# A change to a kernel

A Trainium2 kernel in raw Bass for eight cores. Each change is traced through the code before it is run; then its result is given, and at the end why.

## The inputs

From the reference program:

~~~python
kernel_name = 'mk_seq_preln_d1_jaxref_1024_0ae786'
def setup_inputs(seed: int = 0):
    np.random.seed(seed)
    _w = jnp.asarray
    def _L0_attn_setup():
        import jax, jax.numpy as jnp
        import numpy as np
        DIMS = 1024
        STATE = 2 * DIMS
        EPS = 1e-08
        def _rmsnorm(v, scale):
            d = v.shape[-1]
            n = jnp.sqrt(jnp.sum(v * v, axis=-1, keepdims=True)) * d ** (-0.5)
            return scale * v / (n + EPS)
        key = jax.random.key(seed)
        ks = jax.random.split(key, 5)
        x = jax.random.normal(ks[0], (4, 2048, DIMS), dtype=jnp.float32)
        ls_scale = jnp.ones((DIMS // 2,), dtype=jnp.float32)
        rs_scale = jnp.ones((DIMS // 2,), dtype=jnp.float32)
        split_scale = jnp.full((DIMS,), 0.1, dtype=jnp.float32)
        sk = (1.0 / DIMS) ** 0.5
        Wk = jax.random.uniform(ks[1], (DIMS, STATE), jnp.float32, -sk, sk)
        Wugg = jax.random.uniform(ks[2], (DIMS, 3 * STATE), jnp.float32, -sk, sk)
        so = (1.0 / STATE) ** 0.5
        Wout = jax.random.uniform(ks[3], (STATE, DIMS), jnp.float32, -so, so)
        return {'x': x, 'ls_scale': ls_scale, 'rs_scale': rs_scale, 'split_scale': split_scale, 'Wk': Wk, 'Wugg': Wugg, 'Wout': Wout}
    _L0_attn_in = _L0_attn_setup()
    def _L0_ffn_setup():
        import jax, jax.numpy as jnp
        import numpy as np
        D_MODEL, D_FF, N_EXPERTS, TOP_K = (1024, 4096, 4, 2)
        B, S = (4, 2048)
        key = jax.random.key(seed)
        ks = jax.random.split(key, 7)
        s_r = 1.0 / np.sqrt(D_MODEL)
        s_f = 1.0 / np.sqrt(D_FF)
        return {'x': jax.random.normal(ks[0], (B, S, D_MODEL), dtype=jnp.float32), 'Wr': jax.random.uniform(ks[1], (D_MODEL, N_EXPERTS), jnp.float32, -s_r, s_r), 'br': jnp.zeros((N_EXPERTS,), jnp.float32), 'W1': jax.random.uniform(ks[2], (N_EXPERTS, D_MODEL, D_FF), jnp.float32, -s_r, s_r), 'b1': jax.random.uniform(ks[3], (N_EXPERTS, D_FF), jnp.float32, -s_r, s_r), 'W2': jax.random.uniform(ks[4], (N_EXPERTS, D_FF, D_MODEL), jnp.float32, -s_f, s_f), 'b2': jax.random.uniform(ks[5], (N_EXPERTS, D_MODEL), jnp.float32, -s_f, s_f)}
    _L0_ffn_in = _L0_ffn_setup()
    _d = {
        "L0_attn_x": _L0_attn_in["x"],
        "L0_attn_ls_scale": _L0_attn_in["ls_scale"],
        "L0_attn_rs_scale": _L0_attn_in["rs_scale"],
        "L0_attn_split_scale": _L0_attn_in["split_scale"],
        "L0_attn_Wk": _L0_attn_in["Wk"],
        "L0_attn_Wugg": _L0_attn_in["Wugg"],
        "L0_attn_Wout": _L0_attn_in["Wout"],
        "L0_ffn_Wr": _L0_ffn_in["Wr"],
        "L0_ffn_br": _L0_ffn_in["br"],
        "L0_ffn_W1": _L0_ffn_in["W1"],
        "L0_ffn_b1": _L0_ffn_in["b1"],
        "L0_ffn_W2": _L0_ffn_in["W2"],
        "L0_ffn_b2": _L0_ffn_in["b2"],
    }
    _x0 = _d["L0_attn_x"]
    _d["L0_attn_x"] = jax.random.normal(jax.random.fold_in(jax.random.key(seed), 1), (8, 4096, 1024), dtype=_x0.dtype)
    del _x0
    return _d
~~~

## The kernel

This version passes the check below. Parts that the changes do not touch are left out, as marked.

~~~python
import contextlib
import numpy as np
import concourse.bass as bass
import concourse.mybir as mybir
from concourse.bass_utils import run_bass_kernel_spmd
F32 = mybir.dt.float32
BF16 = mybir.dt.bfloat16
I32 = mybir.dt.int32
AF = mybir.ActivationFunctionType
ALU = mybir.AluOpType
AX = mybir.AxisListType
D = 1024
S = 4096
# ... lines 14 to 16 left out
T = 512
MT = 4
KC = 8
NCH = S // T
NT = S // 128
JF = 32
# ... lines 23 to 25 left out
         + [(1, c, j) for c in range(NCH) for j in range(8, 16)])
UNIT = {u: i for i, u in enumerate(UNITS)}
# ... lines 28 to 39 stand in the diff
GOFF = [4 + 4 * NF + sum(GS[:k]) for k in range(NG)]
P0 = [{"E": 0, "F": 4 + 4 * k, "G": GOFF[min(k, NG - 1)]}[kind] for kind, k in ORDER]
NTL = 4 + 4 * NF + sum(GS)
TC = [sum(PT[:b]) for b in range(NP + 1)]
CAP = 6144
NSLOT = NE * CAP
PAD = S
R = 12
SLOT = (8, 9, 10, 11, 0, 1, 2, 3, 4, 5, 6, 7)
LN_EPS = 1e-5
# ... lines 50 to 60 stand in the diff
    def wait(self):
        if self.at is not None:
            self.eng.wait_ge(self.sem[self.at], self.n[self.at])
    def inc(self, instr, name):
        instr.then_inc(self.sem[name], 1)
        self.n[name] = self.n.get(name, 0) + 1
        self.at = name
def gate_value(i, w):
# ... lines 69 to 74 stand in the diff
    if i == 1:
        return [(1, 0), (1, 1)]
# ... lines 77 to 79 left out
        return [(i // 8 + 1, i % 8 - 1)]
    return []
def pos_bank(c):
    return 6 if c < NCH - 2 else 4 + c - (NCH - 2)
# ... lines 84 to 90 stand in the diff
    return 6 + f % 2 if b == 0 else 4 * ((b + 1) % 2) + f
def build_program():
# ... lines 93 to 107 left out
    sW1 = nc.dram_tensor("sW1", [NE, 8, 128, KC, 512], BF16, kind="Internal").ap()
# ... lines 109 to 121 left out
    with contextlib.ExitStack() as stack:
        E = stack.enter_context
        idb = E(nc.sbuf_tensor("idb", [128, 128], BF16))
        tri = E(nc.sbuf_tensor("tri", [128, 128], BF16))
        ones = E(nc.sbuf_tensor("ones", [128, 128], BF16))
        sc_sb = E(nc.sbuf_tensor("sc_sb", [128, KC], F32))
# ... lines 128 to 148 left out
        aa = E(nc.sbuf_tensor("aa", [128, NT], F32))
        bb = E(nc.sbuf_tensor("bb", [128, NT], F32))
        bn2 = E(nc.sbuf_tensor("bn2", [128, 2, 2, 6], F32))
        mv2 = E(nc.sbuf_tensor("mv2", [128, NT, 2], F32))
        ve = E(nc.sbuf_tensor("ve", [128, NT], F32))
        r2 = E(nc.sbuf_tensor("r2", [128, NT], F32))
        nb2 = E(nc.sbuf_tensor("nb2", [128, NT], F32))
        lraw = E(nc.sbuf_tensor("lraw", [128, NT, 3], F32))
# ... lines 157 to 159 left out
        d2 = E(nc.sbuf_tensor("d2", [128, MT], F32))
# ... lines 161 to 164 left out
        rc = E(nc.sbuf_tensor("rc", [128, NE], F32))
        cmb = E(nc.sbuf_tensor("cmb", [128, 2, NE], BF16))
# ... lines 167 to 172 stand in the diff
        kmax = E(nc.sbuf_tensor("kmax", [128, 1], F32))
        oh = E(nc.sbuf_tensor("oh", [128, NE], F32))
# ... lines 175 to 196 left out
        xnT = phase_a.enter_context(nc.sbuf_tensor("xnT", [128, 2, KC, T], BF16))
# ... lines 198 to 213 left out
        lsrs = early.enter_context(nc.sbuf_tensor("lsrs", [128, 2, KC], F32))
# ... lines 215 to 228 left out
        pb = [E(nc.psum_tensor(f"pb{i}", [128, 512], F32)) for i in range(8)]
        pbb = [pb[i][:].bitcast(BF16) for i in range(8)]
        sem = {n: E(nc.semaphore(n)) for n in SEMS}
# ... lines 232 to 238 left out
        def wait_piece_used(eng, n):
            b, i = n // 16, n % 16
            if i < 8:
                eng.wait_ge(sem["p_1"], JF * b + 4 * i + 4)
            else:
# ... lines 244 to 246 left out
                else:
                    eng.wait_ge(sem["p_2"], 2 * TC[b] + (h + 1) * PT[b])
        def sync_program(sp):
            def load_x(c):
                b = c % 2
                if c >= 2:
                    sp.wait_ge(sem["v_x1"], c - 1)
# ... lines 254 to 260 stand in the diff
                sp.wait_ge(sem["p_a"], 4 * ((LAST0[c + 6] if c < 2 else UNIT[(1, c - 2, 15)]) + 1))
                if c < 2:
                    sp.wait_ge(sem[f"st_xn{c % 2}"], 64)
                sp.dma_start(out=xnT[:, c % 2].rearrange("p k t -> p (k t)"),
                             in_=sxn[c].rearrange("p k t -> p (k t)")).then_inc(sem[f"l_xn{c % 2}"], 16)
            def store_outs(c):
                sp.wait_ge(sem["v_o"], LAST0[c] + 1)
                sp.dma_start(out=souts[c].rearrange("p m j t -> p (m j t)"),
                             in_=ost[:, c % 2].rearrange("p m j t -> p (m j t)")).then_inc(sem[f"st_o{c % 2}"], 16)
            def load_xr(t):
                if t >= 4:
                    sp.wait_ge(sem["v_dot"], t - 3)
                    sp.wait_ge(sem["a_hi"], t - 3)
                    sp.wait_ge(sem[f"st_y{t % 4}"], 16 * (t // 4))
                sp.dma_start(out=xr[:, t % 4, :], in_=x_t[t]).then_inc(sem[f"l_xr{t % 4}"], 16)
            def load_om(t):
                c = t // MT
                if t >= 3:
                    sp.wait_ge(sem["p_o"], t - 2)
# ... lines 280 to 286 stand in the diff
            load_x(2)
            store_xnT(0)
            load_x(3)
            store_xnT(1)
            sp.wait_ge(sem["v_set"], 15)
# ... lines 292 to 297 left out
            for c in range(2, NCH):
# ... lines 299 to 302 left out
                if c == NCH - 1:
                    sp.wait_ge(sem["v_x1"], NCH)
                    sp.wait_ge(sem["p_t1"], 4 * NCH)
# ... lines 306 to 312 left out
            sp.wait_ge(sem["v_wrd"], 1)
# ... lines 314 to 318 left out
            def load_b1(b, e):
                sp.dma_start(out=b1c[:, b % 2, :], in_=b1s[:, e * JF:(e + 1) * JF]).then_inc(sem[f"l_b1{b % 2}"], 16)
# ... lines 321 to 323 left out
            def load_piece(b, i, e):
                n = 16 * b + i
                if n >= R:
                    wait_piece_used(sp, n - R)
                src = sW1[e, i] if i < 8 else sW2[e, i - 8]
                sp.dma_start(out=wa[:, SLOT[n % R], :], in_=src.rearrange("p k c -> p (k c)")
                             ).then_inc(sem[f"l_r{n % R}"], 16)
# ... lines 331 to 341 left out
            with sp.register("e0") as r:
                for c in range(1, NCH):
                    if c + 1 < NCH:
                        load_xnT(c + 1)
                    for m in range(MT):
# ... lines 347 to 349 left out
                        if c == NCH - 1 and m == 0:
                            sp.wait_ge(sem["v_s0"], 1)
# ... lines 352 to 363 left out
                sp.wait_ge(sem["p_o"], NT)
                sp.wait_ge(sem["v_dot"], NT)
                first_pieces(r, 8, 16)
            for b in range(1, NP):
                sp.wait_ge(sem["v_sch"], 1 if b == 1 else 2)
                if b >= 2:
                    sp.wait_ge(sem["a_ge"], JF * (b - 1))
                    sp.wait_ge(sem["v_b2"], TC[b - 1])
                with sp.register(f"e{b}") as r:
                    sp.reg_load(r, schi[0:1, PS[b]:PS[b] + 1])
                    for e in range(NE):
                        with sp.If_eq(r, e):
# ... lines 376 to 381 stand in the diff
            own = Own(gp, sem)
            row_end = gp.to_reg(S - 1)
            half_end = gp.to_reg(S // 2 - 1)
            slot_end = gp.to_reg(NSLOT - 1)
            def wstrip(w, lo, n):
                return wk_p[:, :, lo:lo + n] if w == 0 else wugg_p[:, :, {1: 1, 2: 0, 3: 2}[w], lo:lo + n]
            def load_strip(r, jq, w):
                gp.dma_start(out=wa[:, 4 * r + w, :].rearrange("p (k c) -> p k c", k=KC),
                             in_=wstrip(w, 512 * jq, 512)).then_inc(sem[f"l_w{r}{w}"], 16)
            def load_half(h, w):
                gp.dma_start(out=wa[:, w, :].rearrange("p (k c) -> p k c", k=KC)[:, :, 256 * h:256 * h + 256],
                             in_=wstrip(w, 256 * h, 256)).then_inc(sem[f"l_wh{w}" if h == 0 else f"l_w0{w}"], 16)
            def ln1_roots(c):
                gp.wait_ge(sem["v_s1"], c + 1)
                own.inc(gp.tensor_tensor(yy[:], vv[:], half[:, 0:12], ALU.pow), "g_s1")
                own.inc(gp.tensor_tensor(rr[:], vv[:, 8:12], half[:, 12:16], ALU.pow), "g_own")
                own.wait()
                q = slice(4 * c, 4 * c + 4)
                own.inc(gp.tensor_scalar(aa[:, q], rr[:], 1.0, None, ALU.add), "g_own")
                own.inc(gp.tensor_tensor(bb[:, q], nm[:, q], rr[:], ALU.mult), "g_ab")
                own.wait()
            def ln2_roots(t):
                gp.wait_ge(sem["v_var"], t + 1)
                own.inc(gp.tensor_scalar(ve[:, t:t + 1], mv2[:, t, 1:2], LN_EPS, None, ALU.add), "g_own")
# ... lines 406 to 408 left out
                own.inc(gp.tensor_scalar(nb2[:, t:t + 1], mv2[:, t, 0:1], r2[:, t:t + 1], -1.0, ALU.mult, ALU.mult),
                        "g_r2")
# ... lines 411 to 417 stand in the diff
                    gp.indirect_dma_start(
                        out=stab, out_offset=bass.IndirectOffsetOnAxis(ap=sidx[:, c, k, m:m + 1], axis=0),
                        in_=tabr[:, c, k, m, :], in_offset=None,
                        bounds_check=slot_end, oob_is_err=False).then_inc(sem["st_ta" if c < 4 else "st_tb"], 16)
            def gather_tab(b):
                for n in range(P0[b], P0[b] + PT[b]):
# ... lines 424 to 430 stand in the diff
                    gp.indirect_dma_start(
                        out=xg[b % 2][:, m, :], out_offset=None, in_=sxn2[0:S // 2] if b == 0 else sxn2,
                        in_offset=bass.IndirectOffsetOnAxis(ap=gidx[:, P0[b] + m:P0[b] + m + 1], axis=0),
                        bounds_check=half_end if b == 0 else row_end, oob_is_err=False).then_inc(sem[f"l_xg{b % 2}"], 16)
            def scatter_y(b):
                if b == 0:
                    for i in range(4):
# ... lines 438 to 443 stand in the diff
                        out=y_out, out_offset=bass.IndirectOffsetOnAxis(ap=tabc[:, P0[b] + m, 0:1], axis=0),
                        in_=acc[b % 2][:, m, :], in_offset=None,
                        bounds_check=row_end, oob_is_err=False, compute_op=ALU.add).then_inc(sem["st_sc"], 16)
            def iota(ap, pattern, channel):
                gp.iota(ap, pattern=pattern, base=0, channel_multiplier=channel,
                        allow_small_or_imprecise_dtypes=True).then_inc(sem["g_iota"], 1)
            iota(iii[:], [[-1, 128]], 1)
# ... lines 451 to 459 stand in the diff
            iota(bio[:], [[1, NF]], 0)
# ... lines 461 to 469 stand in the diff
            for c in range(NCH):
                for k in range(2):
                    gp.iota(tabr[:, c, k, :, 0], pattern=[[128, MT]], base=512 * c, channel_multiplier=1
                            ).then_inc(sem["g_iota"], 1)
            n_conv = 0
            for i in range(G1):
                if early_chunk(i) and i % 8 == 3:
                    ln1_roots(early_chunk(i))
                if 8 <= i < 12:
                    gp.wait_ge(sem["v_o"], i + 1)
                    load_strip(2, 2, i - 8)
                if i == LAST0[7] - 4:
# ... lines 482 to 488 stand in the diff
            gp.wait_ge(sem["p_a"], 4 * G1)
# ... lines 490 to 492 left out
            for c in range(NCH):
                for k in range(8):
# ... lines 495 to 501 left out
                    if c == 6 and k == 1:
                        gp.wait_ge(sem["v_s0"], 1)
                        gp.wait_ge(sem["st_ta"], 16 * 8 * 4)
                        gather_tab(0)
# ... lines 506 to 509 left out
                    if k in CASTS1[c]:
                        gp.wait_ge(sem["v_o"], i + 1)
# ... lines 512 to 514 left out
            for t in range(NT - 5, NT):
# ... lines 516 to 519 left out
            gp.wait_ge(sem["v_sch"], 1)
            gp.wait_ge(sem["st_tb"], 16 * 8 * 4)
            gather_tab(1)
            for i in range(2):
                gp.wait_ge(sem[f"st_h{i}"], 16 * NT // 2)
            gather_x(1)
            gp.wait_ge(sem["v_sch"], 2)
            gather_tab(2)
            gp.wait_ge(sem["p_o"], NT)
            for b in range(NP):
# ... lines 530 to 537 stand in the diff
                        n_conv += 1
                scatter_y(b)
            gp.wait_ge(sem["st_sc"], 16 * TC[NP])
        def vector_program(dv):
            own = Own(dv, sem)
            def op(instr, name="v_own", wait=True):
                own.inc(instr, name)
                if wait:
                    own.wait()
            dv.wait_ge(sem["g_iota"], 1)
            op(dv.tensor_single_scalar(idb[:], iii[:], 0.0, ALU.is_equal), "v_set", wait=False)
            op(dv.memset(carry[:, :, 0:1], 1.0), "v_set", wait=False)
            op(dv.memset(carry[:, :, 1:2], 0.0), "v_set", wait=False)
            def set_up():
                dv.wait_ge(sem["g_iota"], 7)
                op(dv.tensor_single_scalar(idf[:], iii[:], 0.0, ALU.is_equal), "v_set", wait=False)
                op(dv.tensor_single_scalar(tri[:], iii[:], 0.0, ALU.is_lt), "v_set", wait=False)
                op(dv.memset(ones[:], 1.0), "v_set", wait=False)
                op(dv.memset(cmb[:, 0, :], 0.0), "v_set", wait=False)
                op(dv.memset(lg[:, :, 0:1], 0.0), "v_set", wait=False)
                op(dv.memset(oh[:], 0.0), "v_set", wait=False)
                op(dv.tensor_single_scalar(cmpm[:, :, 0, :], edif[:, :, 0, :], 0.0, ALU.is_gt), "v_set", wait=False)
                op(dv.tensor_single_scalar(cmpm[:, :, 1, :], edif[:, :, 1, :], 0.0, ALU.is_lt), "v_set", wait=False)
                op(dv.memset(tini[:, :, 0:1], PAD), "v_set", wait=False)
                op(dv.memset(tini[:, :, 1:2], 0), "v_set", wait=False)
                dv.wait_ge(sem["l_br"], 16)
                op(dv.tensor_scalar(brd[:], brb[:, 1:4], brb[:, 0:1], None, ALU.subtract), "v_set")
            def ln1_stats(c, m):
                dv.wait_ge(sem[f"l_x{4 * (c % 2) + m}"], 16 * (c // 2 + 1))
# ... lines 567 to 581 left out
                op(dv.tensor_scalar(vv[:, 8:12], st4[:, 0, :], 0.5, LN_EPS, ALU.mult, ALU.add), "v_s1")
# ... lines 583 to 587 left out
            def ln1_apply(c, m):
                if c >= 2:
                    dv.wait_ge(sem["p_t1"], 4 * (c - 1))
                for h in range(2):
# ... lines 592 to 594 left out
                    op(dv.tensor_scalar(xn1[:, c % 2, m, h * 512:(h + 1) * 512],
                                        xl[:, c % 2, m, h * 512:(h + 1) * 512],
                                        nm[:, 4 * c + m:4 * c + m + 1], g8[:, m, h:h + 1],
                                        ALU.add, ALU.mult), name, wait=False)
            def scan(i):
# ... lines 600 to 603 left out
                dv.wait_ge(sem["a_g"], gate_value(i, 1))
                op(dv.tensor_mul(ut[:, b, :], bank[:, 0:512], ut[:, b, :]), "v_u")
# ... lines 606 to 610 left out
                dv.wait_ge(sem["a_g"], gate_value(i, 3))
# ... lines 612 to 618 left out
                op(dv.scalar_tensor_tensor(ost[:, c % 2, :, j % 8, :],
                                           kh[:, b, 1, 1:T + 1].rearrange("p (m t) -> p m t", m=MT),
                                           -1.0, gob[:, b, :].rearrange("p (m t) -> p m t", m=MT),
                                           ALU.mult, ALU.mult), "v_o", wait=False)
            def router_columns():
                dv.wait_ge(sem["l_wr"], 16)
                wr = xr[:].rearrange("p m d -> p (m d)").rearrange("p (d e) -> p d e", e=NE)
                for e in range(1, NE):
                    op(dv.tensor_sub(wrd[:, e - 1, :], wr[:, :, e], wr[:, :, 0]),
                       "v_wrd" if e == NE - 1 else "v_own", wait=False)
            def ln2_stats(t):
                m, (b0, b1) = t % 4, out_banks(t)
                dv.wait_ge(sem["a_base"], t + 1)
                dv.wait_ge(sem["p_o"], t + 1)
                op(dv.tensor_add(xr[:, m, 0:512], xr[:, m, 0:512], pb[b0][:, 0:512]), wait=False)
                op(dv.tensor_add(xr[:, m, 512:1024], xr[:, m, 512:1024], pb[b1][:, 0:512]), "v_add")
# ... lines 635 to 642 left out
            def route_masks(c):
# ... lines 644 to 663 left out
                op(dv.tensor_add(cmb[:, (c + 1) % 2, :], cmb[:, c % 2, :], rc[:]), "v_mk", wait=False)
                op(dv.reduce_sum(l2[:], sel[:, 0], axis=AX.X))
                if c >= 1:
                    dv.wait_ge(sem["a_w"], 2 * c)
                op(dv.tensor_sub(d2[:], l2[:], mx[:]), "v_d2")
# ... lines 669 to 686 left out
            def schedule_full():
                op(dv.scalar_tensor_tensor(nrem[:], oh[:], -512.0, cnt[:, 1, :], ALU.mult, ALU.add))
                op(dv.scalar_tensor_tensor(st_e[:], oh[:], 512.0, eoff[:, 0, :], ALU.mult, ALU.add), wait=False)
# ... lines 690 to 707 left out
            def schedule_ends():
# ... lines 709 to 712 left out
                op(dv.scalar_tensor_tensor(nrem[:], tk[:], -512.0, nrem[:], ALU.mult, ALU.add), wait=False)
                op(dv.scalar_tensor_tensor(st_e[:], tk[:], 512.0, st_e[:], ALU.mult, ALU.add))
                op(dv.tensor_tensor(ktg[:], nrem[:].unsqueeze(2).broadcast_to([128, NE, 12]), kt1[:], ALU.is_gt))
                op(dv.reduce_sum(kk[:], ktg[:], axis=AX.X))
                op(dv.scalar_tensor_tensor(kk[:], kk[:], 4.0, eio[:], ALU.mult, ALU.add))
                for s, n in enumerate(GS):
# ... lines 719 to 721 left out
                    op(dv.scalar_tensor_tensor(ejk[:], ohg[:], 1.0, eio[:], ALU.mult, ALU.mult,
                                               accum_out=esl[:, 1 + f:2 + f]))
                    op(dv.scalar_tensor_tensor(ejk[:], ohg[:], 1.0, st_e[:], ALU.mult, ALU.mult,
                                               accum_out=sl[:, f:f + 1]))
                    op(dv.scalar_tensor_tensor(st_e[:], ohg[:], 128.0 * n, st_e[:], ALU.mult, ALU.add), wait=False)
                    op(dv.scalar_tensor_tensor(kk[:], ohg[:], -4.0 * n, kk[:], ALU.mult, ALU.add))
                    op(dv.tensor_max(kk[:], kk[:], eio[:]), wait=False)
# ... lines 729 to 737 stand in the diff
                kc = KC // t
                bank = pbb[t2_bank(b, f)]
                dv.wait_ge(sem["p_x"], TC[b] + f + 1)
                op(dv.tensor_copy(xT[:, kc * f:kc * f + kc, 0:128 * t],
                                  bank[:, 0:1024].rearrange("p (k t) -> p k t", k=kc)), "v_xT", wait=False)
            for c in range(2):
# ... lines 744 to 746 left out
                ln1_scale(c)
                for m in range(MT):
# ... lines 749 to 755 stand in the diff
                ec, k = early_chunk(i), i % 8
                if ec:
# ... lines 758 to 790 left out
            ln2_dots(NT - 5)
            route_masks(NCH - 2)
            for t in range(NT - 4, NT):
                ln2_stats(t)
                if t == NT - 1:
# ... lines 796 to 801 stand in the diff
            gather_index(1)
            for b in range(NP):
                t = PT[b]
# ... lines 805 to 807 left out
                if b == 0:
                    for i in range(4):
                        dv.wait_ge(sem[f"st_y{i}"], 16 * NT // 4)
                    dv.wait_ge(sem["a_hi"], NT)
                elif b == 1:
                    dv.wait_ge(sem["p_o"], NT)
                    for i in range(2):
                        dv.wait_ge(sem[f"st_h{i}"], 16 * NT // 2)
                else:
                    dv.wait_ge(sem["st_sc"], 16 * TC[b - 1])
                for m in range(t):
                    n = P0[b] + m
                    op(dv.tensor_scalar(ac_[:, m, :], b2b[:, b % 2, :], w[:, n, 1:2], None, ALU.mult),
                       "v_b2", wait=m == t - 1)
# ... lines 822 to 836 left out
        def scalar_program(ac):
            own = Own(ac, sem)
            def op(instr, name="a_own", wait=True):
                own.inc(instr, name)
                if wait:
                    own.wait()
            def evict_x1(c, f):
                ac.wait_ge(sem["p_t1"], 4 * c + f + 1)
                if c == 0:
                    ac.wait_ge(sem["v_set"], 4)
                elif c >= 2 and f == 0:
                    ac.wait_ge(sem["p_a"], 4 * (LAST0[c - 2] + 1))
                    ac.wait_ge(sem[f"st_xn{c % 2}"], 16 * (c // 2))
                for k in range(2):
                    kc = 2 * f + k
                    op(ac.activation(xnT[:, c % 2, kc, :], pbb[t1_bank(c, f)][:, k * 512:(k + 1) * 512],
                                     AF.Copy, scale=sc_sb[:, kc:kc + 1]), "a_f", wait=False)
            def gates(i):
                j, b = UNITS[i][2], i % 2
                if i >= 2:
                    ac.wait_ge(sem["v_o"], i - 1)
                else:
                    ac.wait_ge(sem["v_set"], 4)
                op(ac.copy(kh[:, b, 0, 0:1], carry[:, j, 0:1]), wait=False)
                for w in (0, 1, 3):
                    ac.wait_ge(sem["p_a"], 4 * i + w + 1)
                    dst = {0: kh[:, b, 0, 1:T + 1], 1: ut[:, b, :], 3: gob[:, b, :]}[w]
                    op(ac.activation(dst, pb[(4 * i + w) % 6][:, 0:512], AF.Sigmoid), "a_g", wait=False)
            def residual(t):
                ac.wait_ge(sem[f"l_xr{t % 4}"], 16 * (t // 4 + 1))
                op(ac.activation(xr[:, t % 4, :], xr[:, t % 4, :], AF.Identity,
                                 bias=bb[:, t:t + 1], scale=aa[:, t:t + 1]), "a_base", wait=False)
            def store_y(t):
                ac.wait_ge(sem["v_add"], t + 1)
                ac.dma_start(out=y_t[t], in_=xr[:, t % 4, :]).then_inc(sem[f"st_y{t % 4}"], 16)
            def normed(t):
                ac.wait_ge(sem["g_r2"], t + 1)
                if t >= 2:
                    ac.wait_ge(sem[f"st_h{t % 2}"], 16 * (t // 2))
                op(ac.activation(hi[:, t % 2, :], xr[:, t % 4, :], AF.Identity,
                                 bias=nb2[:, t:t + 1], scale=r2[:, t:t + 1]), "a_hi")
# ... lines 878 to 883 stand in the diff
            ac.dma_start(allow_slow_non_contiguous=True, out=lsrs[:, 0, 0:4],
                         in_=ls_in.rearrange("(a p) -> p a", p=128)).then_inc(sem["l_c"], 16)
            ac.dma_start(allow_slow_non_contiguous=True, out=lsrs[:, 0, 4:8],
# ... lines 887 to 893 stand in the diff
                for c, half in turned_after(i):
                    evict_x1(c, 2 * half)
                    evict_x1(c, 2 * half + 1)
                if i == 3:
                    ac.wait_ge(sem["p_b1"], 1)
                    op(ac.copy(b1s[:], pb[6][:, 0:128]), "a_b1", wait=False)
# ... lines 900 to 912 left out
            for t in range(NT - 4, NT - 1):
                residual(t)
            store_y(NT - 5)
            normed(NT - 5)
            residual(NT - 1)
            weights(NCH - 2)
            for t in range(NT - 4, NT - 1):
                store_y(t)
                normed(t)
            for b in range(NP):
                n = 128 * PT[b]
                ac.wait_ge(sem[f"l_b1{b % 2}"], 16 * (b // 2 + 1))
                for j in range(JF):
                    if b == 0 and j == 4:
# ... lines 927 to 933 stand in the diff
                                     bias=b1c[:, b % 2, j:j + 1]), "a_ge", wait=False)
        def tensor_program(pe):
# ... lines 936 to 942 stand in the diff
                        i = pe.transpose(pbb[t1_bank(c, f)][:, k * 512 + m * 128:k * 512 + (m + 1) * 128],
                                         xn1[:, c % 2, m, kc * 128:(kc + 1) * 128], idb[:])
                i.then_inc(sem["p_t1"], 1)
            def first_transposes():
                pe.wait_ge(sem["v_set"], 1)
                for m in range(MT):
                    if m < MT - 1:
                        pe.wait_ge(sem["v_xm"], m + 1)
                    else:
                        pe.wait_ge(sem["v_x1"], 1)
                    for f in range(4):
                        for k in range(2):
                            kc = 2 * f + k
                            i = pe.transpose(pbb[t1_bank(0, f)][:, k * 512 + m * 128:k * 512 + (m + 1) * 128],
                                             xn1[:, 0, m, kc * 128:(kc + 1) * 128], idb[:])
                        if m == MT - 1:
                            i.then_inc(sem["p_t1"], 1)
            def wait_bank(q):
# ... lines 961 to 963 left out
                if w == 2:
                    pe.wait_ge(sem["v_u"], i + 1)
                else:
                    pe.wait_ge(sem["a_g"], gate_value(i, w))
# ... lines 968 to 973 left out
                return None
# ... lines 975 to 982 stand in the diff
                    q = 4 * i + w
                    wait_bank(q)
                    if landed_weights(i):
                        name, n = landed_weights(i)
# ... lines 987 to 992 stand in the diff
            def out_projection(t):
                c, m = t // MT, t % MT
                b0, b1 = out_banks(t)
                if m == 0:
                    pe.wait_ge(sem["v_o"], UNIT[(1, c, 15)] + 1)
                if c < NCH - 1:
                    pe.wait_ge(sem[f"l_om{t % 3}"], 16 * (t // 3 + 1))
                elif m == 0:
# ... lines 1001 to 1007 stand in the diff
                    if m == 1 and c >= 1:
                        pe.wait_ge(sem["v_slot"], c)
                    if c == NCH - 2 and m >= 2:
                        pe.wait_ge(sem["v_xT"], 2 * (m - 1))
# ... lines 1012 to 1024 left out
            def positions(c):
                bank = pb[pos_bank(c)]
                pe.wait_ge(sem["v_mk"], c + 1)
                pe.wait_ge(sem["v_add"], 4 * c + 5 if c < NCH - 2 else NT - 1)
# ... lines 1029 to 1036 left out
            def transposes2(b, f):
                t = PT[b]
                kc = KC // t
                for k in range(kc):
                    for m in range(t):
                        col = 128 * (k * t + m)
                        i = pe.transpose(pbb[t2_bank(b, f)][:, col:col + 128],
                                         xg[b % 2][:, m, (kc * f + k) * 128:(kc * f + k + 1) * 128], idb[:])
                i.then_inc(sem["p_x"], 1)
            def landed_rows(b):
                pe.wait_ge(sem[f"l_xg{b % 2}"], 16 * sum(PT[k] for k in range(b + 1) if k % 2 == b % 2))
            def landed(n):
                pe.wait_ge(sem[f"l_r{n % R}"], 16 * (n // R + 1))
            first_transposes()
            for i in range(G1):
                projections(i)
                for c, half in turned_after(i):
                    transposes1(c, 2 * half)
                    transposes1(c, 2 * half + 1)
# ... lines 1056 to 1062 stand in the diff
            for c in range(NCH):
                for k in range(8):
# ... lines 1065 to 1069 left out
                    if c == NCH - 1 and k in (4, 6):
                        if k == 4:
                            landed_rows(0)
                        pe.wait_ge(sem["v_add"], 4 * (c - 1) + k // 2)
                        transposes2(0, k - 4)
                        transposes2(0, k - 3)
            for t in range(NT - 4, NT):
                out_projection(t)
            for b in range(NP):
                t = PT[b]
                n = 128 * t
                pe.wait_ge(sem["v_xT"], TC[b + 1])
                if b == 0:
                    pe.wait_ge(sem["v_add"], NT - 2)
                else:
                    pe.wait_ge(sem["v_ev"], 2 * TC[b - 1] + PT[b - 1])
# ... lines 1086 to 1093 stand in the diff
                        i = pe.matmul(pb[p1_bank(b, j)][:, 0:n], lhsT=wa[:, sl_, col:col + 128],
                                      rhs=xT[:, kc, 0:n], start=(kc == 0), stop=(kc == KC - 1))
                    i.then_inc(sem["p_1"], 1)
                    if b == 0 and j == 3:
                        positions(NCH - 2)
# ... lines 1099 to 1105 stand in the diff
                for h in range(2):
                    to = p2_bank(b, h)
                    for g in range(4):
                        piece = 16 * b + 8 + 4 * h + g
                        landed(piece)
                        sl_ = SLOT[piece % R]
                        if h == 0 and g == 2 and b + 1 < NP:
                            pe.wait_ge(sem["a_ge"], JF * (b + 1))
                            landed_rows(b + 1)
                            for f in range(PT[b + 1]):
                                transposes2(b + 1, f)
                        if h == 1 and g == 0:
                            pe.wait_ge(sem["a_ge"], JF * (b + 1))
                            if b + 1 < NP:
                                pe.wait_ge(sem["v_xT"], TC[b + 1] + min(t, PT[b + 1]))
                        for jj in range(8):
                            j = 8 * g + jj
                            if h == 0 and j >= 28:
                                pe.wait_ge(sem["a_ge"], JF * b + j + 1)
# ... lines 1125 to 1167 left out
~~~

## The check

Each version is built for the chip and then run in the instruction-level simulator with its race detector on. The run must end, and the outputs must be finite and agree with the reference within bounds. A version can fail by a data race, a semaphore race, a deadlock, NaN or inf, wrong values, a read of memory that it has not written, or a refusal by the build. The simulator fills memory that was never written with NaN and refuses most reads of bytes that still belong to an earlier tile.

## Change 1, to the kernel above

~~~diff
--- before.py
+++ after.py
@@ -28,12 +28,12 @@
 LAST0 = {c: UNIT[(0, c, 7)] for c in range(NCH)}
 G1 = 64
 REGION = (0, 1, 2, 0)
-CASTS1 = ((), (1, 3, 5, 7), (1, 3, 5, 7), (1, 3, 5, 7), (1, 3, 5, 7), (1, 3, 5, 7), (1, 3, 5), ())
+CASTS1 = ((),) + ((0, 1, 3, 5, 7),) * 5 + ((1, 3, 5), ())
 NF = 12
 GS = (4, 2, 2, 2, 2, 1, 1, 1)
 NG = len(GS)
 ORDER = [("E", 0), ("F", 0), ("F", 1), ("F", 2), ("F", 3), ("F", 4), ("G", 1), ("F", 5), ("G", 5), ("F", 6), ("G", 2),
-         ("F", 7), ("G", 6), ("F", 8), ("G", 3), ("F", 9), ("G", 7), ("F", 10), ("G", 4), ("G", 0), ("F", 11)]
+         ("F", 7), ("G", 6), ("F", 8), ("G", 3), ("F", 9), ("G", 4), ("F", 10), ("G", 0), ("F", 11), ("G", 7)]
 NP = len(ORDER)
 PT = [GS[k] if kind == "G" else 4 for kind, k in ORDER]
 PS = [{"E": 0, "F": 1 + k, "G": 1 + NF + k}[kind] for kind, k in ORDER]
@@ -50,11 +50,11 @@
 RMS_EPS = 1e-8
 SEMS = ("l_c l_br l_b1v l_wh0 l_wh1 l_wh2 l_wh3 l_w00 l_w01 l_w02 l_w03 l_w10 l_w11 l_w12 l_w13 l_w20 l_w21 l_w22 l_w23 "
         "l_wo l_wr l_tini st_xn0 st_xn1 l_xn0 l_xn1 st_o0 st_o1 l_om0 l_om1 l_om2 l_omt l_xr0 l_xr1 l_xr2 l_xr3 "
-        "st_y0 st_y1 st_y2 st_y3 st_h0 st_h1 cv0 cv1 cv2 cv3 st_ta st_tb l_id0 l_id1 l_b10 l_b11 l_b20 l_b21 "
+        "st_y0 st_y1 st_y2 st_y3 st_h0 st_h1 cv0 cv1 cv2 cv3 st_ta st_tb l_b10 l_b11 l_b20 l_b21 "
         "l_xg0 l_xg1 st_sc g_iota g_own g_s1 g_ab g_r2 p_a p_t1 p_o p_pos p_b1 p_x p_1 p_2 p_2p "
-        "a_own a_g a_f a_base a_hi a_w a_b1 a_ge "
-        "v_own v_set v_u v_o v_s1 v_xm v_x1 v_add v_var v_dot v_mk v_d2 v_slot v_tab v_s0 v_sch v_gi v_xT v_b2 v_ev v_wrd"
-        ).split() + [f"l_x{i}" for i in range(8)] + [f"l_r{i}" for i in range(R)]
+        "a_own a_g a_f a_th a_base a_hi a_w a_b1 a_ge "
+        "v_own v_set v_u v_o v_s1 v_xm v_f0 v_w7 v_x1 v_add v_var v_dot v_mk v_d2 v_slot v_tab v_s0 v_sch v_gi v_xT v_b2 v_ev v_wrd"
+        ).split() + [f"l_x{i}" for i in range(8)] + [f"l_r{i}" for i in range(R)] + [f"l_id{b}" for b in range(NP)]
 class Own:
     def __init__(self, eng, sem):
         self.eng, self.sem, self.n, self.at = eng, sem, {}, None
@@ -69,6 +69,8 @@
     return 3 * i + {0: 1, 1: 2, 3: 3}[w]
 def out_banks(t):
     return (2 * (t - 28), 2 * (t - 28) + 1) if 28 <= t < 31 else (6, 7)
+def turned(c):
+    return 8 * c + 4
 def early_chunk(i):
     return 2 + i // 8 if i < 48 else None
 def turned_after(i):
@@ -84,7 +86,9 @@
 def t1_bank(c, f):
     return f if c == 0 else 6 + f % 2
 def p1_bank(b, j):
-    return 4 * (b % 2) + j % 4
+    return (0, 1, 2, 3, 6, 7)[j % 6] if b == 0 else 4 * (b % 2) + j % 4
+def p1_depth(b):
+    return 6 if b == 0 else 4
 def p2_bank(b, h):
     return 4 * ((b + 1 + h) % 2)
 def t2_bank(b, f):
@@ -167,6 +171,8 @@
         slot = E(nc.sbuf_tensor("slot", [128, MT, NE], F32))
         sel = E(nc.sbuf_tensor("sel", [128, 2, MT, NE], F32))
         tabr = E(nc.sbuf_tensor("tabr", [128, NCH, 2, MT, 2], I32))
+        th = E(nc.sbuf_tensor("th", [128, MT], F32))
+        dum = E(nc.sbuf_tensor("dum", [128, 1], F32))
         sidx = E(nc.sbuf_tensor("sidx", [128, NCH, 2, MT], I32))
         cnt = E(nc.sbuf_tensor("cnt", [128, 2, NE], F32))
         kk = E(nc.sbuf_tensor("kk", [128, NE], F32))
@@ -254,7 +260,9 @@
                 for m in range(MT):
                     sp.dma_start(out=xl[:, b, m, :], in_=x_t[4 * c + m]).then_inc(sem[f"l_x{4 * b + m}"], 16)
             def store_xnT(c):
-                sp.wait_ge(sem["a_f"], 8 * (c + 1))
+                sp.wait_ge(sem["a_f"], turned(c))
+                if c == 0:
+                    sp.wait_ge(sem["v_f0"], 4)
                 sp.dma_start(out=sxn[c].rearrange("p k t -> p (k t)"),
                              in_=xnT[:, c % 2].rearrange("p k t -> p (k t)")).then_inc(sem[f"st_xn{c % 2}"], 16)
             def load_xnT(c):
@@ -280,7 +288,7 @@
                 sp.wait_ge(sem[f"st_o{c % 2}"], 16 * (c // 2 + 1))
                 sp.dma_start(out=om[:, t % 3], in_=souts[c][:, t % MT]).then_inc(sem[f"l_om{t % 3}"], 16)
             load_x(0)
-            sp.wait_ge(sem["l_x3"], 16)
+            sp.wait_ge(sem["l_wh3"], 16)
             load_x(1)
             sp.dma_start(out=b1v[:], in_=b1_in.rearrange("e (x y) -> (e x) y", y=128)).then_inc(sem["l_b1v"], 16)
             sp.dma_start(out=brb[:], in_=br_in[None, :].broadcast_to([128, NE])).then_inc(sem["l_br"], 16)
@@ -376,6 +384,8 @@
                             sp.wait_ge(sem[f"cv{e}"], 256)
                             load_b1(b, e)
                             load_b2(b, e)
+                            if b == 1:
+                                sp.wait_ge(sem["l_xg1"], 16 * PT[1])
                             for i in range(16):
                                 load_piece(b, i, e)
         def gpsimd_program(gp):
@@ -411,7 +421,10 @@
             def scatter_table(c, k):
                 if k == 0:
                     gp.wait_ge(sem["v_tab"], c + 1)
-                    gp.wait_ge(sem["a_w"], 2 * c + 2)
+                    if c < NCH - 1:
+                        gp.wait_ge(sem["a_w"], 2 * c + 2)
+                    else:
+                        gp.wait_ge(sem["v_w7"], 2)
                     if c == 0:
                         gp.wait_ge(sem["l_tini"], 16)
                 for m in range(MT):
@@ -424,7 +437,7 @@
                     gp.indirect_dma_start(
                         out=tabc[:, n, :], out_offset=None, in_=stab,
                         in_offset=bass.IndirectOffsetOnAxis(ap=tix[:, n:n + 1], axis=0),
-                        bounds_check=slot_end, oob_is_err=False).then_inc(sem[f"l_id{b % 2}"], 16)
+                        bounds_check=slot_end, oob_is_err=False).then_inc(sem[f"l_id{b}"], 16)
             def gather_x(b):
                 gp.wait_ge(sem["v_gi"], b + 1)
                 for m in range(PT[b]):
@@ -438,6 +451,8 @@
                         gp.wait_ge(sem[f"st_y{i}"], 16 * NT // 4)
                 else:
                     gp.wait_ge(sem["st_sc"], 16 * TC[b])
+                if b + 1 < NP and PT[b + 1] < MT:
+                    gp.wait_ge(sem["p_1"], JF * (b + 2))
                 for m in range(PT[b]):
                     gp.wait_ge(sem["v_ev"], 2 * TC[b] + PT[b] + m + 1)
                     gp.indirect_dma_start(
@@ -451,9 +466,8 @@
             own.inc(gp.memset(half[:, 0:12], 0.5), "g_own")
             own.inc(gp.memset(half[:, 12:16], -0.5), "g_own")
             own.wait()
-            for h in range(2):
-                for w in range(4):
-                    load_half(h, w)
+            for w in range(4):
+                load_half(0, w)
             iota(eio[:], [[1, NE]], 0)
             iota(kio[:], [[1, 2]], 0)
             iota(pm[:], [[128, MT]], 1)
@@ -461,9 +475,12 @@
             iota(eoff[:], [[0, MT], [CAP, NE]], 0)
             iota(edif[:], [[-1, NE], [0, 2], [1, NE]], 0)
             ln1_roots(0)
+            gp.wait_ge(sem["l_x7"], 16)
+            for w in range(4):
+                load_half(1, w)
+            ln1_roots(1)
             for w in range(4):
                 load_strip(1, 1, w)
-            ln1_roots(1)
             gp.iota(kt[:], pattern=[[0, NE], [T, 8]], base=T, channel_multiplier=0,
                     allow_small_or_imprecise_dtypes=True).then_inc(sem["g_iota"], 1)
             iota(kt1[:], [[0, NE], [128, 12]], 0)
@@ -482,7 +499,7 @@
                     gp.wait_ge(sem["p_a"], 4 * (i + 1))
                     for w in range(4):
                         load_strip(0, 3, w)
-                if 16 <= i < 56 and i % 8 in (1, 2, 4, 5, 6):
+                if 16 <= i < 48 and i % 8 in (1, 2, 4, 5, 6):
                     gp.wait_ge(sem["v_o"], i + 1)
                     conv(gp, n_conv)
                     n_conv += 1
@@ -530,8 +547,8 @@
                 if b + 2 < NP:
                     gp.wait_ge(sem["p_x"], TC[b + 1])
                     gather_x(b + 2)
-                if b + 3 < NP:
-                    gather_tab(b + 3)
+                for k in {0: (3,), 1: (4, 5), 2: (6, 7, 8, 9), 3: (10, 11, 12, 13, 14), 4: (15, 16, 17, 18, 19, 20)}.get(b, ()):
+                    gather_tab(k)
                 if 1 <= b < 5:
                     for _ in range(4):
                         conv(gp, n_conv)
@@ -729,9 +746,8 @@
                     op(dv.tensor_scalar(tix[:, GOFF[s]:GOFF[s] + n], pm[:, 0:n], sl[:, f:f + 1], None, ALU.add))
                 op(dv.tensor_copy(schi[:, 1 + NF:1 + NF + NG], esl[:, 1 + NF:1 + NF + NG]), "v_sch")
             def gather_index(b):
-                n = sum(PT[k] for k in range(b + 1) if k % 2 == b % 2)
                 q = slice(P0[b], P0[b] + PT[b])
-                dv.wait_ge(sem[f"l_id{b % 2}"], 16 * n)
+                dv.wait_ge(sem[f"l_id{b}"], 16 * PT[b])
                 op(dv.tensor_single_scalar(gidx[:, q], tabc[:, q, 0], float(S - 1), ALU.min), "v_gi", wait=False)
             def evict_x(b, f):
                 t = PT[b]
@@ -749,7 +765,11 @@
                     ln1_apply(c, m)
                 if c == 0:
                     dv.wait_ge(sem["l_c"], 48)
-                    op(dv.tensor_mul(sc_sb[:], lsrs[:, 0, :], lsrs[:, 1, :]), "v_set", wait=False)
+                    op(dv.tensor_mul(sc_sb[:], lsrs[:, 0, :], lsrs[:, 1, :]), "v_set")
+                    for kc in range(4, KC):
+                        dv.wait_ge(sem["p_t1"], kc // 2 + 1)
+                        op(dv.tensor_scalar(xnT[:, 0, kc, :], pbb[kc // 2][:, (kc % 2) * 512:(kc % 2 + 1) * 512],
+                                            sc_sb[:, kc:kc + 1], None, ALU.mult), "v_f0", wait=False)
             set_up()
             for i in range(G1):
                 scan(i)
@@ -796,6 +816,10 @@
                     route_rows(NCH - 2)
                 ln2_dots(t)
             route_masks(NCH - 1)
+            dv.wait_ge(sem["a_th"], 1)
+            for k in range(2):
+                op(dv.tensor_scalar(tabr[:, NCH - 1, k].bitcast(F32)[:, :, 1], th[:], -0.5 if k == 0 else 0.5, 0.5,
+                                    ALU.mult, ALU.add), "v_w7", wait=False)
             route_rows(NCH - 1)
             schedule_full()
             schedule_ends()
@@ -878,6 +902,9 @@
                 ac.dma_start(out=xn2_t[t], in_=hi[:, t % 2, :]).then_inc(sem[f"st_h{t % 2}"], 16)
             def weights(c):
                 ac.wait_ge(sem["v_d2"], c + 1)
+                if c == NCH - 1:
+                    op(ac.activation(th[:], d2[:], AF.Tanh, scale=0.5), "a_th", wait=False)
+                    return
                 for k in range(2):
                     op(ac.activation(tabr[:, c, k].bitcast(F32)[:, :, 1], d2[:], AF.Sigmoid,
                                      scale=-1.0 if k == 0 else 1.0), "a_w", wait=False)
@@ -887,7 +914,9 @@
                          in_=rs_in.rearrange("(a p) -> p a", p=128)).then_inc(sem["l_c"], 16)
             ac.dma_start(allow_slow_non_contiguous=True, out=lsrs[:, 1, :],
                          in_=sp_in.rearrange("(a p) -> p a", p=128)).then_inc(sem["l_c"], 16)
-            for f in range(4):
+            ac.wait_ge(sem["v_set"], 1)
+            op(ac.activation(dum[:], idb[:, 0:1], AF.Sigmoid), wait=False)
+            for f in range(2):
                 evict_x1(0, f)
             for i in range(G1):
                 gates(i)
@@ -927,7 +956,7 @@
                         store_y(NT - 1)
                     if b == 0 and j == 6:
                         normed(NT - 1)
-                    if b == 0 and j == 11:
+                    if b == 0 and j == 10:
                         weights(NCH - 1)
                     ac.wait_ge(sem["p_1"], JF * b + j + 1)
                     op(ac.activation(h1[:, j, 0:n], pb[p1_bank(b, j)][:, 0:n], AF.Gelu,
@@ -936,7 +965,7 @@
             def transposes1(c, f):
                 n = 4 * c + f
                 pe.wait_ge(sem["v_x1"], c + 1)
-                pe.wait_ge(sem["a_f"], 2 * (n - 1))
+                pe.wait_ge(sem["a_f"], 2 * (n - 1) - 4)
                 for k in range(2):
                     kc = 2 * f + k
                     for m in range(MT):
@@ -975,8 +1004,8 @@
             def projections(i):
                 g, c, j = UNITS[i]
                 r = REGION[j // 4]
-                if g == 0:
-                    pe.wait_ge(sem["a_f"], 8 * (c + 1))
+                if g == 0 and i > 0:
+                    pe.wait_ge(sem["a_f"], turned(c))
                 elif j == 8:
                     pe.wait_ge(sem[f"l_xn{c % 2}"], 16 * (c // 2 + 1))
                 for w in range(4):
@@ -987,6 +1016,11 @@
                         pe.wait_ge(sem[f"{name}{w}"], n)
                     for kc in range(KC):
                         col = kc * 512 + (j % 4) * 128
+                        if q == 0:
+                            if kc < 4:
+                                pe.wait_ge(sem["a_f"], kc + 1)
+                            else:
+                                pe.wait_ge(sem["v_f0"], kc - 3)
                         p = pe.matmul(pb[q % 6][:, 0:512], lhsT=wa[:, 4 * r + w, col:col + 128],
                                       rhs=xnT[:, c % 2, kc, :], start=(kc == 0), stop=(kc == KC - 1))
                     p.then_inc(sem["p_a"], 1)
@@ -1001,7 +1035,7 @@
                     pe.wait_ge(sem["l_omt"], 64)
                 if t == 0:
                     pe.wait_ge(sem["l_wo"], 64)
-                    pe.wait_ge(sem["a_f"], 8 * NCH)
+                    pe.wait_ge(sem["a_f"], turned(NCH - 1))
                 if t < 28 or t == NT - 1:
                     if t >= 1:
                         pe.wait_ge(sem["v_add"], min(t, 28))
@@ -1056,7 +1090,7 @@
                 if i == 3:
                     pe.wait_ge(sem["l_b1v"], 16)
                     pe.wait_ge(sem["v_set"], 15)
-                    pe.wait_ge(sem["a_f"], 16)
+                    pe.wait_ge(sem["a_f"], turned(1))
                     pe.transpose(pb[6][:, 0:128], b1v[:], idf[:]).then_inc(sem["p_b1"], 1)
                 if i == 11:
                     pe.wait_ge(sem["a_b1"], 1)
@@ -1086,8 +1120,10 @@
                 for j in range(JF):
                     if j % 4 == 0:
                         landed(16 * b + j // 4)
-                    if j >= 4:
-                        pe.wait_ge(sem["a_ge"], JF * b + j - 3)
+                    if j >= p1_depth(b):
+                        pe.wait_ge(sem["a_ge"], JF * b + j - p1_depth(b) + 1)
+                    if b == 0 and j == 4:
+                        pe.wait_ge(sem["v_add"], NT)
                     sl_ = SLOT[(16 * b + j // 4) % R]
                     for kc in range(KC):
                         col = kc * 512 + (j % 4) * 128
@@ -1099,7 +1135,7 @@
                     if b == 0 and j == 12:
                         positions(NCH - 1)
                 if b == 0:
-                    pe.wait_ge(sem["v_add"], NT)
+                    pe.wait_ge(sem["a_ge"], 30)
                     pe.wait_ge(sem["v_slot"], NCH)
                 else:
                     pe.wait_ge(sem["v_ev"], 2 * TC[b])
~~~

### Trace

Step 1. The hunks in order.
- `CASTS1`, `ORDER`: conv placement in the second half; the last G pieces are reordered.
- `SEMS`: adds `a_th`, `v_f0`, `v_w7` and one `l_id{b}` per piece; drops `l_id0 l_id1` from the string.
- `turned(c)=8*c+4`; `p1_bank`/`p1_depth`: six banks 0,1,2,3,6,7 for b=0.
- `th` and `dum` tensors, one `[128,4]`, one `[128,1]`, F32.
- `store_xnT`: waits `turned(c)`, plus `v_f0` 4 for c=0.
- sync: `load_x(1)` waits on `l_wh3` instead of `l_x3`; b=1 pieces wait on `l_xg1`.
- `scatter_table`: for c=7 waits `v_w7`. `gather_tab`: `l_id{b}`. `scatter_y`: a wait on `p_1`.
- gpsimd: `load_half(1,...)` moves after `l_x7`; the conv range is 16..47; table gathers are batched.
- vector: `gather_index` count; xnT chunks 4..7 of c=0 evicted by DVE; tanh-based weights for c=7.
- scalar: a dummy Sigmoid; only f=0,1 evicted for c=0; `weights(7)` at j=10.
- tensor: `transposes1` threshold, per-kc waits in `projections`, `turned` elsewhere, phase-1 depth and the wait before phase 2.

Step 2. Conv count. Before, i in 16..55 gave 5 groups of 5, which is 25, and CASTS1 gave 5*4+3=23, total 48. Now 4*5=20 and 5*5+3=28, total 48. The number of conversions before the piece loop is the same.

Step 3. `a_f` totals. c=0 now adds 2*2=4, each later c adds 8. `turned(0)=4`, `turned(1)=12`, `turned(7)=60=4+56`. In `transposes1`, c=1, f=2: n=6, the threshold is 2*5-4=6, which is 4 from c=0 plus 2 from (1,0). That is the last user of bank 6. For f=0 the threshold is 2, and banks 6 and 7 were not used by c=0. The counts agree.

Step 4. DVE eviction for c=0. `first_transposes` writes bank f with p_t1 reaching f+1. DVE reads `pbb[kc // 2]`: kc=4,5 from bank 2 after p_t1>=3, kc=6,7 from bank 3 after p_t1>=4. The pointer scalar `sc_sb[:, kc:kc+1]` was written by the preceding `op(..., "v_set")`, which now waits. PSUM may be read at bf16 and the output is SBUF, so the operands are legal. `store_xnT(0)` waits for both `a_f` 4 and `v_f0` 4, so SBUF is complete before the store.

Step 5. First projection. For i=0 the whole-tile wait is removed: `if g == 0 and i > 0`. In its place, inside the kc loop at q=0: `if kc < 4: pe.wait_ge(sem["a_f"], kc + 1)`, otherwise `v_f0` >= kc-3. Reads of `xnT[:, 0, kc, :]` are covered, since chunk kc is the (kc+1)th ACT increment, or the (kc-3)th DVE increment.

The output is the other side: is the destination bank free? The matmul writes `pb[q % 6][:, 0:512]` with q=0, that is, bank 0, all 512 fp32 columns, on the first matmul (`start=(kc == 0)`).

Bank 0 holds the transposes of chunks 0 and 1: `t1_bank(0, 0)` returns f=0. ACT's `evict_x1(0, 0)` reads it twice:
- k=0: `pbb[0][:, 0:512]`, bytes 0..1023, `a_f` to 1;
- k=1: `pbb[0][:, 512:1024]`, bytes 1024..2047, `a_f` to 2.

By hand: kc=0 waits only for `a_f` >= 1. At that point ACT has finished k=0; k=1 follows on its queue with `wait=False` and need not have started or finished. PE may then issue the kc=0 matmul and write fp32 columns 0..511, of which columns 256..511 are exactly the bytes k=1 reads. The wait for `a_f` >= 2 stands before the kc=1 matmul, one matmul late.

Step 6. Does something else order it? `wait_bank(0)` stands before the loop; three of its lines are left out, and the printed ones wait for gate results (`v_u`, `a_g`) of an earlier unit. Unit 0 has no earlier unit, and unit 0's own gate results come after this matmul, so none of those signals can stand for bank 0's eviction. The `landed_weights(0)` wait concerns DMAs issued by gpsimd, and those wait for nothing from ACT. `first_transposes` is earlier on PE and waits only for DVE. `v_f0` is waited on from kc=4. Nothing printed orders ACT's k=1 read before PE's kc=0 write.

The Trainium skill's PSUM page says a TensorE write and a ScalarE read of one bank and quadrant at once is a collision. Here even the bytes overlap. Formerly `a_f` >= 8 stood before every matmul of this unit and closed this.

Step 7. Banks 1 to 3 for q=1..3. By then PE has passed `a_f` >= 4 and `v_f0` >= 4, so those banks are drained. Only bank 0 is exposed.

Step 8. Start-up order. sync waits `l_wh3`, loaded by gpsimd before `ln1_roots(0)`; gpsimd then waits `l_x7` 16, supplied by `load_x(1)`. `load_x(0)` was issued first, so `v_s1` 1 arrives. No cycle. `load_x(3)` cannot raise `l_x7` early, because it waits on `v_x1` 2, which comes after `ln1_roots(1)`.

Step 9. Phase 1 with six banks. At b=0 PE waits `v_add` 30, so banks 0..3 are free after t=28,29. Before j=4 (bank 6) it waits `v_add` 32, which covers t=31 in banks 6,7. j=6 reuses bank 0 with `a_ge` >= 1. Phase 2, h=0 starts at bank 4: banks 6,7 were last used by j=28,29, covered by `a_ge` 30; banks 4,5 held the positions, covered by `v_slot` 8. h=1 waits for `a_ge` 32. These hold.

Step 10. Weights for c=7. sigmoid(-d)=0.5-0.5*tanh(d/2), matching the -0.5/0.5 constants. DVE waits `a_th`; ACT reaches j=10 once gelu 0..9 are issued, which needs PE through j=9 and `v_add` 32, both available without route_rows(7). `scatter_table(7)` waits `v_w7` 2. No deadlock appears.

Step 11. `l_id{b}` with 16*PT[b] is one count per piece, and each gather writes its own columns of `tabc`. The added `p_1` wait in `scatter_y(b)` is for piece b+1, whose phase 1 does not need that scatter. Nothing fails there on the printed lines.

Step 12. Weighing. The one fault is bank 0 at unit 0: PE's first matmul is released one activation too early against ACT's k=1 read. If the read loses, chunk 1 of xnT would also be wrong, but the unordered pair exists on every schedule and a race detector should report it first. The forecast is a data race on PSUM bank 0.

Verdict before the run: it fails with a data race (chance of passing: 4 in 100).

### Result

The version failed with a data race.

~~~text
PsumBankConflict: PSUM bank conflict (core 0): PE WRITE(pb0) and the earlier Activation READ(pb0) both use PSUM bank 0, partitions 0-31, and nothing orders them: the earlier instruction is Activation instruction #6 and engine PE is only synchronized with Activation instructions through #5.
Prior Instruction I-8015 : ACT Activation out=[dt.bfloat16@xnT_set+512:[[8192, 128], [1, 512]]] in=[dt.bfloat16@pb0_set+512:[[1024, 128], [1, 512]], 0, dt.float32@sc_sb_set+1:[[8, 128], [1, 1]], 0] func=ActivationFunctionType.Copy  update:S[a_f]++1
Current Instruction I-10857 :  PE Matmult out=[dt.float32@pb0_set:[[512, 128], [1, 512]]] in=[dt.bfloat16@xnT_set:[[8192, 128], [1, 512]], dt.bfloat16@wa_set:[[49152, 128], [1, 128]]] start_tensor_calc=True stop_tensor_calc=False tile_size=(128, 128) tile_position=(0, 0) 
~~~

## Trying a fix

Step 5 found it. The message's Activation #6, chunk 1's copy with `sc_sb` column 1, reads the upper half of `pb0`, while PE's `start=(kc == 0)` matmul is synchronized only through #5, chunk 0's copy. Before kc=0, PE needs `a_f` >= 2; banks 1 to 3 already drain before their matmuls.

~~~diff
--- before.py
+++ after.py
@@ -1019,5 +1019,5 @@
                         if q == 0:
                             if kc < 4:
-                                pe.wait_ge(sem["a_f"], kc + 1)
+                                pe.wait_ge(sem["a_f"], max(kc + 1, 2))
                             else:
                                 pe.wait_ge(sem["v_f0"], kc - 3)
~~~

The first matmul now waits until ACT has finished both reads of bank 0, and the waits for chunks 2 to 7 stay as they were. Both ACT copies depend only on transposes that PE issued earlier, so no cycle arises and no count or space total changes. The remaining risk is a second fault in the large change, hidden by this early stop, perhaps in the table gathers or the late weights, where several ordering lines are left out. Chance of passing: 77 in 100.

The patched version passed the check.

The pass confirms that `a_f` >= 2 before kc=0 closes the reported pair, and no second fault appeared. The patched version was not run on a chip. The patch cures the fault, giving up only the overlap of the first matmul with chunk 1's copy. One such wait ahead of the kc loop would serve too. The forecast's "depend only on transposes" is false: `evict_x1` at c=0 also has `ac.wait_ge(sem["v_set"], 4)`; still no cycle follows.

## Why change 1 failed

The deciding rule: the first matmul into a bank must be ordered after every earlier reader of that bank in a quadrant it writes, and each matmul after the writer of its operand chunk. The per-chunk wait covered only the operand. The earlier wait for `a_f` 8 ahead of the whole unit covered both.

On a chip (not run), the PSUM page says a TensorE write and a ScalarE read of one bank and quadrant at once raise `PSUM_COLLISION`, and the colliding read mostly gets wrong data; here the bytes overlap too.

The trace in hindsight. The forecast before the first run was right, for the right cause. Step 5 decided it. Step 6 rightly leaned on what `wait_bank(0)` could wait for, three of whose lines are left out; the failing run settles that nothing there orders the pair.

Steps 2, 3, 9 and 11 hold on a recount: conversions 48 and 48; `turned(7)` 60; `transposes1(1, 2)` threshold 6; phase-1 banks at j=28 and 29 are 6 and 7, within `a_ge` 30; `p_1` and `l_id` counts.

Step 10 leaves out `normed(NT - 1)`, whose `g_r2` wait also precedes j=10. The patched version, with the same lines, settles that start-up, six-bank phase 1 and tanh weights pass this check.

To carry over. When one whole-tile wait is split into per-chunk waits, check that the first matmul is still ordered after the earlier readers of its destination PSUM bank, and not only after the write of its operand chunk.
